# A change to a kernel

A Trainium2 kernel in raw Bass. Each change is traced through the code before it is run; then its result is given, and at the end why.

## The inputs

From the reference program:

~~~python
kernel_name = 'mk_gnn_ffn_d1_gnn_r8_c108a9'
~~~

The reference program's inputs, by name, type and shape:

~~~text
x: float32 [6250, 256]
src: int32 [206250]
dst: int32 [206250]
L0_gnn_W_heads: float32 [8, 64, 256]
L0_gnn_b_heads: float32 [8, 64]
L0_gnn_a_heads: float32 [8, 128]
L0_gnn_g_heads: float32 [8, 64]
L0_gnn_beta_heads: float32 [8, 64]
L0_gnn_W_out: float32 [256, 512]
L0_gnn_b_out: float32 [256]
L0_gnn_a_out: float32 [512]
L0_gnn_g_out: float32 [256]
L0_gnn_beta_out: float32 [256]
L0_ffn_router_w: float32 [8, 256]
L0_ffn_w1: float32 [8, 256, 256]
L0_ffn_b1: float32 [8, 256]
L0_ffn_w2: float32 [8, 256, 256]
L0_ffn_b2: float32 [8, 256]
~~~

## The kernel

This version passes the check below. Parts that the changes do not touch are left out, as marked.

~~~python
import concourse.bass as bass
from concourse import mybir
from contextlib import ExitStack
FP32 = mybir.dt.float32
BF16 = mybir.dt.bfloat16
FP16 = mybir.dt.float16
I32 = mybir.dt.int32
U16 = mybir.dt.uint16
U32 = mybir.dt.uint32
ALU = mybir.AluOpType
ACT = mybir.ActivationFunctionType
AX = mybir.AxisListType
P = 128
NODES = 6250
FEAT = 256
HEADS = 8
HDIM = 64
# ... lines 18 to 23 left out
BLOCKS = NODES // NB
# ... lines 25 to 29 left out
PARTS = 6
PCOLS = ECOLS // PARTS
assert PARTS * PCOLS == ECOLS
PART_TILES = (EP * PCOLS + 2 * (P - 1) * BLOCKS) // P
GROUP = 4
RUN = 2
PER = GROUP // RUN
assert PER * RUN == GROUP
MOST_RUNS = (EDGES + RUN * P * BLOCKS) // (RUN * P)
MOST_TILES = MOST_RUNS * RUN
LANE_GROUPS = 2
STEPS = -(-MOST_TILES // (GROUP * LANE_GROUPS)) * GROUP * LANE_GROUPS
COLS = -(-STEPS // P) * P
RUNS = STEPS // RUN
GROUPS = STEPS // GROUP
LANE_RING = 2
LANE_CHUNKS = GROUPS // LANE_GROUPS
assert LANE_CHUNKS * LANE_GROUPS == GROUPS
PIECES = 3
SCORE_AHEAD = 3
ENTRIES = GROUPS + SCORE_AHEAD
DST_LOW = 1024
# ... lines 52 to 59 stand in the diff
ROW1 = HD + HEADS
ROW2 = FEAT + 4
class Chain:
    def __init__(self, eng, sem, base=0):
        self.eng, self.sem, self.base, self.n = eng, sem, base, 0
    def mark(self, ins):
        ins.then_inc(self.sem, 1)
        self.n += 1
    def wait(self):
        self.eng.wait_ge(self.sem, self.base + self.n)
def hold(eng, sem, value, scratch):
    eng.wait_ge(sem, value)
    eng.sem_inc(scratch, 1)
def column(ap, width):
    return ap.unsqueeze(2).to_broadcast([ap.shape[0], ap.shape[1], width])
def middle(ap, count):
    return ap.unsqueeze(1).to_broadcast([ap.shape[0], count, ap.shape[1]])
class Stage:
    def __init__(self, nc, ctx, sems, name):
        self.nc, self.ctx, self.sems, self.name = nc, ctx, sems, name
    def sb(self, name, shape, dt=FP32):
        return self.ctx.enter_context(self.nc.sbuf_tensor(f"{self.name}_{name}", shape, dt))
    def ps(self, name, shape, dt=FP32):
        return self.ctx.enter_context(self.nc.psum_tensor(f"{self.name}_{name}", shape, dt))
    def sem(self, name):
        return self.sems.enter_context(self.nc.semaphore(f"{self.name}_{name}"))
    def block(self):
        return self.ctx.enter_context(self.nc.Block())
def constants(nc, ctx, sems):
    st = Stage(nc, ctx, sems, "const")
# ... lines 90 to 96 left out
    with ExitStack() as inner:
        block = inner.enter_context(nc.Block())
        @block.gpsimd
        def _(pool):
            nc.gpsimd.memset(k["ident"][:, :], 0.0).then_inc(zeroed, 1)
            nc.gpsimd.memset(k["eps"][:, :], LN_EPS)
            nc.gpsimd.iota(k["iota"][:, :], pattern=[[1, P]], base=0, channel_multiplier=0,
                           allow_small_or_imprecise_dtypes=True)
            nc.gpsimd.iota(k["iota_p"][:, :], pattern=[[0, 1]], base=0, channel_multiplier=1,
                           allow_small_or_imprecise_dtypes=True)
            pool.wait_ge(zeroed, 1)
            nc.gpsimd.affine_select(out=k["ident"][:, :], in_=k["ident"][:, :], compare_op=ALU.not_equal,
                                    fill=1.0, base=0, pattern=[[-1, P]], channel_multiplier=1).then_inc(counted, 1)
    return k
def project_heads(nc, sems, k, x, w_heads, b_heads, a_heads, table1, s_src1):
    with ExitStack() as ctx:
        st = Stage(nc, ctx, sems, "proj")
# ... lines 114 to 129 left out
        ps_t = st.ps("ps_t", [P, 2, 512])
        ps_h = st.ps("ps_h", [P, 2, 512])
        ps_s = st.ps("ps_s", [P, 2, 512])
# ... lines 133 to 136 left out
        w_turned, w_kept, wa_made, wa_kept = (st.sem(n) for n in ("w_turned", "w_kept", "wa_made", "wa_kept"))
# ... lines 138 to 141 left out
        block = st.block()
# ... lines 143 to 146 left out
        @block.sync
        def _(sp):
# ... lines 149 to 155 left out
            for h in range(HEADS):
                at = slice(h % 2 * HDIM, h % 2 * HDIM + HDIM)
                for side in range(2):
                    column_of = side * HEADS + h
                    sp.dma_start(a_cols[at, h // 2, column_of:column_of + 1],
# ... lines 161 to 164 left out
            def chunk(c):
                last = isinstance(c, int)
                for b in range(CHUNK_BLOCKS):
                    sp.wait_ge(rows_made, c * CHUNK_BLOCKS + b + 1)
                    first = c * (CHUNK_BLOCKS * NB) + b * NB
                    at = slice(first, first + NB) if last else bass.ds(first, NB)
                    sp.dma_start(table1[at, :], rows[0:NB, b % 2, :]).then_inc(stored[b % 2], 16)
# ... lines 172 to 174 left out
        @block.gpsimd
# ... lines 176 to 183 left out
        @block.vector
        def _(dve):
# ... lines 186 to 190 left out
            def chunk(c):
# ... lines 192 to 207 left out
                for b in range(CHUNK_BLOCKS):
# ... lines 209 to 211 left out
                    nc.vector.tensor_tensor(rows[0:NB, b % 2, 0:HD], ps_h[0:NB, b % 2, :], b_row[0:NB, :], ALU.add)
                    nc.vector.tensor_tensor(rows[0:NB, b % 2, HD:ROW1], ps_s[0:NB, b % 2, HEADS:2 * HEADS],
                                            ba_row[0:NB, HEADS:2 * HEADS], ALU.add)
                    at = g if last else bass.ds(g, 1)
                    out = s_src1[0:NB, at, :] if last else s_src1[0:NB, at, :].rearrange("p o h -> p (o h)")
# ... lines 217 to 220 left out
        @block.scalar
        def _(act):
            act.wait_ge(w_turned, 1)
            for f in range(FEAT // P):
                nc.scalar.activation(w_t[:, f, :], ps_h[:, f, :], ACT.Copy).then_inc(w_kept, 1)
# ... lines 226 to 228 left out
            nc.scalar.activation(ba_row[:, :], ps_t[:, 0, 0:2 * HEADS], ACT.Copy).then_inc(wa_kept, 1)
            def chunk(c):
# ... lines 231 to 235 left out
                for b in range(CHUNK_BLOCKS):
                    g = c * CHUNK_BLOCKS + b
                    act.wait_ge(turned, g + 1)
                    nc.scalar.activation(normed_t[:, b % 2, :, :],
                                         ps_t[:, b % 2, 0:FEAT // P * NB].rearrange("p (f n) -> p f n", n=NB),
                                         ACT.Copy).then_inc(turn_kept, 1)
            both(act, chunk)
        @block.tensor
        def _(pe):
            pe.wait_ge(w_loaded, 16)
            for f in range(FEAT // P):
                for q in range(HD // P):
                    ins = nc.tensor.transpose(ps_h[:, f, q * P:(q + 1) * P], w_rows[:, q, f * P:(f + 1) * P], k["ident"][:, :])
# ... lines 249 to 255 left out
            for q in range(HD // P):
                ins = nc.tensor.matmul(ps_t[:, 0, 0:2 * HEADS], b_wide[:, q, :], a_cols[:, q, :],
                                       start=q == 0, stop=q == HD // P - 1)
            ins.then_inc(wa_made, 1)
            pe.wait_ge(w_kept, FEAT // P)
            pe.wait_ge(wa_kept, 1)
            def chunk(c):
                pe.wait_ge(is_normed, c + 1)
                def turn(b):
                    for f in range(FEAT // P):
                        ins = nc.tensor.transpose(ps_t[:, b % 2, f * NB:(f + 1) * NB], normed[0:NB, b, f * P:(f + 1) * P],
                                                  k["ident"][0:NB, 0:NB])
                    ins.then_inc(turned, 1)
                turn(0)
                for b in range(CHUNK_BLOCKS):
# ... lines 271 to 274 left out
                    if b + 1 < CHUNK_BLOCKS:
                        turn(b + 1)
                    for f in range(FEAT // P):
                        nc.tensor.matmul(ps_h[0:NB, b % 2, :], normed_t[:, b % 2, f, :], w_t[:, f, :],
# ... lines 279 to 284 left out
def sort_edges(nc, sems, k, src, dst, node_of, local_of, step_info, first_row, lane_rows):
    with ExitStack() as ctx:
        st = Stage(nc, ctx, sems, "sort")
# ... lines 288 to 297 left out
        before = st.sb("before", [P, P])
# ... lines 299 to 335 left out
        SLOTS = 5
        COLUMNS = 25
        assert PCOLS % COLUMNS == 0 and COLUMNS % SLOTS == 0
        SCALED = (1, 3, 4)
# ... lines 340 to 350 left out
        def later(row, rows, dt):
            at = member_all[:, row * 2 * COLS:(row + rows) * 2 * COLS]
            return at.bitcast(dt).rearrange("p (r s) -> p r s", r=rows)
# ... lines 354 to 356 left out
        nowhere = goes_to[0:1, 0, 0:RUNS]
        lane_t = st.sb("lane_t", [P, COLS // P, P], BF16)
        block_row = st.sb("block_row", [1, RUNS + 2])
        bank_row = part_i[0:1, 0:RUNS].bitcast(FP32)
# ... lines 361 to 365 left out
        ps_a, ps_b = st.ps("ps_a", [P, 2, 512]), st.ps("ps_b", [P, 2, 512])
        ps_c, ps_d = st.ps("ps_c", [P, 2, 512]), st.ps("ps_d", [P, 2, 512])
        ps_r = [ps_b[:, 0, :], ps_b[:, 1, :], ps_c[:, 0, :], ps_c[:, 1, :]]
        block = st.block()
        @block.sync
# ... lines 371 to 376 left out
        @block.gpsimd
        def _(pool):
# ... lines 379 to 383 left out
            nc.gpsimd.memset(run_each[:, :], float(RUN)).then_inc(s["zeroed"], 1)
# ... lines 385 to 389 left out
            nc.gpsimd.iota(count_tiles[:, :], pattern=[[1, COLS]], base=0, channel_multiplier=0, **exact)
            nc.gpsimd.iota(count_tiles_h[:, :], pattern=[[1, PART_TILES]], base=0, channel_multiplier=0, **exact)
            nc.gpsimd.iota(lanes_h[:, :], pattern=[[1, P]], base=0, channel_multiplier=0, **exact)
            pool.wait_ge(s["zeroed"], 5)
            nc.gpsimd.affine_select(out=before[:, :], in_=before[:, :], compare_op=ALU.is_gt, fill=0.0, base=0,
                                    pattern=[[1, P]], channel_multiplier=-1)
            nc.gpsimd.affine_select(out=step_back[:, :], in_=k["ident"][:, :], compare_op=ALU.not_equal, fill=-1.0,
                                    base=-1, pattern=[[1, P]], channel_multiplier=-1)
            nc.gpsimd.affine_select(out=one_column[:, :], in_=one_column[:, :], compare_op=ALU.not_equal, fill=1.0,
                                    base=-P, pattern=[[1, 2 * P]], channel_multiplier=0)
            nc.gpsimd.affine_select(out=one_each[:, :], in_=one_each[:, :], compare_op=ALU.is_gt, fill=0.0,
                                    base=BLOCKS, pattern=[[0, 1]], channel_multiplier=-1)
            nc.gpsimd.affine_select(out=run_each[:, :], in_=run_each[:, :], compare_op=ALU.is_gt, fill=0.0,
                                    base=BLOCKS, pattern=[[0, 1]], channel_multiplier=-1)
            nc.gpsimd.affine_select(out=far[:, :], in_=far[:, :], compare_op=ALU.not_equal, fill=NOWHERE,
                                    base=-BLOCKS, pattern=[[0, 1]], channel_multiplier=1).then_inc(s["shaped"], 1)
            pool.wait_ge(s["route_used"], PARTS * TB)
            nc.gpsimd.iota(nowhere[:, :], pattern=[[0, RUNS // NOWHERES], [1, NOWHERES]], base=BLOCKS, channel_multiplier=0, **exact)\
                .then_inc(s["shaped"], 1)
        @block.vector
        def _(dve):
# ... lines 411 to 421 left out
            seq.mark(nc.vector.tensor_scalar(high[:, :], high[:, :], MAGIC, None, ALU.add))
            seq.wait()
            seq.mark(nc.vector.tensor_scalar(key[:, :], high[:, :], -MAGIC, None, ALU.add))
            seq.wait()
            seq.mark(nc.vector.tensor_scalar(high[:, :], high[:, :], -MAGIC, -float(NB), ALU.add, ALU.mult))
            seq.wait()
            seq.mark(nc.vector.scalar_tensor_tensor(high[:, :], low[:, :], float(P), high[:, :], ALU.add, ALU.add))
            seq.wait()
            seq.mark(nc.vector.scalar_tensor_tensor(high[:, :], scratch_i[:, :], float(P), high[:, :], ALU.mult, ALU.add))
# ... lines 431 to 435 left out
            for part in range(PARTS):
# ... lines 437 to 454 left out
                seq.mark(nc.vector.scalar_tensor_tensor(count_i[:, :], upto[:, PCOLS - 1:PCOLS], float(P - 1), first_edge[:, :],
# ... lines 456 to 464 left out
                seq.mark(nc.vector.scalar_tensor_tensor(first_edge[:, :], first_tile[:, part:part + 1], float(P), first_edge[:, :],
# ... lines 466 to 469 left out
                seq.mark(nc.vector.tensor_scalar(total[:, :], upto[:, :], 1.0 / 512, MAGIC, ALU.mult, ALU.add))
                seq.wait()
                seq.mark(nc.vector.tensor_scalar(start[0:BLOCKS, :], total[0:BLOCKS, :], -MAGIC, 512.0, ALU.add, ALU.mult))
# ... lines 473 to 475 left out
                for b in range(BLOCKS):
                    turn = b + part * BLOCKS
                    dve.wait_ge(s["ranked"], turn + 1)
                    dve.wait_ge(s["rank_used"], turn + RANKS)
                    nc.vector.copy_predicated(place[:, part, :], member[:, b * PCOLS:(b + 1) * PCOLS].bitcast(U16),
                                              ps_r[b % RANKS][0:EP, 0:PCOLS]).then_inc(s["rank_used"], 1)
            seq.mark(nc.vector.tensor_scalar(count_i[:, :], done[:, :], float(RUN * P - 1), None, ALU.add))
# ... lines 483 to 485 left out
            seq.mark(nc.vector.scalar_tensor_tensor(tiles_all[:, :], count_i[:, :], float(RUN), run_each[:, :], ALU.mult, ALU.max))
# ... lines 487 to 490 left out
            seq.mark(nc.vector.scalar_tensor_tensor(size_key[:, :], tiles_all[:, :], float(P), k["iota_p"][:, :], ALU.mult, ALU.add))
# ... lines 492 to 513 left out
            nc.vector.tensor_scalar(first_row[:, :], ps_a[0:1, 1, 0:BLOCKS], float(NB), None, ALU.mult)
            for part in range(PARTS):
# ... lines 516 to 523 left out
                with dve.Fori(0, PCOLS // COLUMNS) as i:
                    for j in range(COLUMNS):
                        n = i * COLUMNS + j
                        slot = j % SLOTS
                        at = bass.ds(n, 1)
                        value_at = bass.ds(n + part * PCOLS, 1)
                        dve.wait_ge(s["slot_used"], n + part * PCOLS + 1)
                        if slot in SCALED:
                            nc.vector.tensor_scalar(plain_lane[:, SCALED.index(slot), :], lanes_h[:, :], lane[:, at], None,
                                                    ALU.is_equal).then_inc(s["lane_made"], 1)
                        else:
                            nc.vector.tensor_scalar(by_lane[:, slot, 0, :], lanes_h[:, :], lane[:, at], low[:, value_at],
                                                    ALU.is_equal, ALU.mult)
                            nc.vector.tensor_scalar(by_lane[:, slot, 1, :], lanes_h[:, :], lane[:, at], high[:, value_at],
                                                    ALU.is_equal, ALU.mult)
                        nc.vector.tensor_scalar(by_tile[:, slot, :], count_tiles_h[:, :], tile[:, at], None, ALU.is_equal)\
# ... lines 540 to 543 left out
                nc.vector.scalar_tensor_tensor(packed[:, :], high_sb[:, :], float(DST_LOW), ps_a[:, part % 2, 0:PART_TILES],
# ... lines 545 to 548 left out
                for t in range(TB):
                    n = part * TB + t
                    w = min(P, PART_TILES - t * P)
                    seq.mark(nc.vector.tensor_scalar(step_of[0:w, n:n + 1], ps_d[0:w, part % 2, t:t + 1], k["iota_p"][0:w, :],
                                                     float(t * P), ALU.add, ALU.add))
# ... lines 554 to 557 left out
                if n >= 2:
                    dve.wait_ge(s["route_used"], n - 1)
                nc.vector.tensor_scalar(goes_to[0:w, n % 2, :], count_tiles[0:w, :], step_of[0:w, n:n + 1], None,
                                        ALU.is_equal).then_inc(s["route_made"], 1)
            dve.wait_ge(s["route_used"], PARTS * TB)
            seq.mark(nc.vector.tensor_copy(final_i[:, 0:2 * QUARTER].rearrange("p (q t) -> p q t", q=2), ps_a[:, :, 0:QUARTER]))
            seq.mark(nc.vector.tensor_copy(final_i[:, 2 * QUARTER:].rearrange("p (q t) -> p q t", q=2), ps_b[:, :, 0:QUARTER]))
            seq.wait()
            seq.mark(nc.vector.tensor_scalar(part_i[:, :], final_i[:, :], 17, None, ALU.logical_shift_right))
            seq.mark(nc.vector.tensor_scalar(part2_i[:, :], final_i[:, :], DST_LOW - 1, None, ALU.bitwise_and))
            seq.wait()
            seq.mark(nc.vector.tensor_scalar(count_tiles[:, :], part_i[:, :], -1.0, 0.0, ALU.add, ALU.max))
            seq.wait()
            seq.mark(nc.vector.scalar_tensor_tensor(node_of[:, :], count_tiles[:, :], float(DST_LOW), part2_i[:, :],
                                                    ALU.mult, ALU.add))
            seq.wait()
            seq.mark(nc.vector.tensor_scalar(part2_i[:, :], final_i[:, :], 10, P - 1, ALU.logical_shift_right, ALU.bitwise_and))
            seq.mark(nc.vector.tensor_scalar(count_tiles[:, :], part_i[:, :], 0.0, NO_NODE, ALU.is_equal, ALU.mult))
            seq.wait()
            nc.vector.tensor_tensor(local_of[:, :], count_tiles[:, :], part2_i[:, :], ALU.add).then_inc(s["local_made"], 1)
            dve.wait_ge(s["block_known"], 4)
# ... lines 579 to 600 stand in the diff
            bank_of(blocks, for_pe(0, 0, SCORE_AHEAD), for_pe(96, 0, SCORE_AHEAD))
            seq.mark(nc.vector.tensor_scalar(here, blocks, 1.0, None, ALU.add))
            seq.wait()
            bank_of(here, for_pe(0, 1, SCORE_AHEAD), for_pe(96, 1, SCORE_AHEAD))
# ... lines 605 to 617 stand in the diff
                .then_inc(s["row_cleared"], 1)
            for part in range(PARTS):
                act.wait_ge(s["numbered"], part + 1)
                nc.scalar.activation(total[:, :], ps_d[:, 0, 0:PCOLS], ACT.Copy).then_inc(s["totals_out"], 1)
            act.wait_ge(s["step_made"], 1)
            act.wait_ge(s["row_cleared"], 1)
            ids = step_info[0:1, :].rearrange("p (e k r) -> p e k r", k=3, r=PER)
            EACH = QUARTER // GROUP
            for q in range(4):
                last_steps = (ps_c, ps_d)[q // 2][:, q % 2, 0:QUARTER].rearrange("p (g r j) -> p g r j", r=PER, j=RUN)[:, :, :, RUN - 1]
                n = min(EACH, GROUPS - q * EACH)
                nc.scalar.activation(ids[:, q * EACH:q * EACH + n, 2, :], last_steps[32:33, 0:n, :], ACT.Copy)
                at = slice(1 + q * EACH * PER, 1 + (q * EACH + n) * PER)
                nc.scalar.activation(block_row[:, at].rearrange("p (g r) -> p g r", r=PER), last_steps[0:1, 0:n, :], ACT.Copy, bias=-1.0)\
                    .then_inc(s["block_known"], 1)
            for part in range(PARTS):
                with act.Fori(0, PCOLS // COLUMNS) as i:
                    for j in range(COLUMNS):
                        if j % SLOTS in SCALED:
                            here, slot = SCALED.index(j % SLOTS), j % SLOTS
                            n = j // SLOTS * len(SCALED) + here
                            hold(act, s["lane_made"], i * PER_TURN + (part * SCALED_PART + n + 1), s["held_act"])
                            value_at = bass.ds(i * COLUMNS + (part * PCOLS + j), 1)
                            nc.scalar.activation(by_lane[:, slot, 0, :], plain_lane[:, here, :], ACT.Copy, scale=low[:, value_at])
                            nc.scalar.activation(by_lane[:, slot, 1, :], plain_lane[:, here, :], ACT.Copy,
# ... lines 643 to 653 left out
            for q, ps in enumerate((ps_c[:, 0, :], ps_c[:, 1, :], ps_d[:, 0, :], ps_d[:, 1, :])):
                n = min(4, COLS // P - 4 * q)
                nc.scalar.activation(lane_t[:, 4 * q:4 * q + n, :], ps[:, 0:n * P].rearrange("p (n l) -> p n l", l=P), ACT.Copy)\
                    .then_inc(s["lane_kept"], 1)
        @block.tensor
        def _(pe):
# ... lines 660 to 701 left out
            for part in range(PARTS):
# ... lines 703 to 705 left out
                both_numbers = [ps[:, part % 2, 0:PART_TILES] for ps in (ps_a, ps_b)]
                for ps in both_numbers:
                    nc.tensor.matmul(ps, zeros_h[:, 0:P], zeros_h[:, :], start=True, stop=False)
                with pe.Fori(0, PCOLS // COLUMNS) as i:
                    for j in range(COLUMNS):
# ... lines 711 to 715 left out
                        for number, ps in enumerate(both_numbers):
                            ins = nc.tensor.matmul(ps, by_lane[:, slot, number, :], by_tile[:, slot, :], start=False, stop=False)
                        ins.then_inc(s["slot_used"], 1)
                for ps in both_numbers:
                    ins = nc.tensor.matmul(ps, zeros_h[:, 0:P], zeros_h[:, :], start=False, stop=True)
# ... lines 721 to 752 left out
    def __init__(self, *works):
        self.works = [w for w in works if w is not None]
        self.due = [next(w, None) for w in self.works]
    def upto(self, step):
        while True:
            ready = [(d, n) for n, d in enumerate(self.due) if d is not None and (step is None or d <= step)]
            if not ready:
                return
            n = min(ready)[1]
            self.due[n] = next(self.works[n], None)
def done_by(rank):
    return STEPS if rank == BLOCKS - 1 else RUN * (MOST_RUNS * (rank + 1) // BLOCKS)
AHEAD = 2
TURN_AHEAD = 4
LATE = 4
EACH_TURN = {"zeroed": 1, "split": 4, "is_split": 1, "hot_made": GROUPS, "turn_made": GROUPS, "scored": GROUPS, "reduced": GROUPS,
             "added": GROUPS, "leaky": GROUPS, "is_weight": GROUPS, "brought": GROUPS, "ready": STEPS, "summed": RUNS, "taken": RUNS}
def aggregate(nc, sems, k, name, s, layer, table, row, width, heads, s_src, node_of, local_of, step_info, lane_rows, sums_of,
              beside, loads=()):
    with ExitStack() as ctx:
        st = Stage(nc, ctx, sems, name)
        by_row = heads > 1
# ... lines 775 to 780 stand in the diff
        lanes = st.sb("lanes", [P, LANE_RING, LANE_GROUPS * GROUP * P], BF16)
        pieces = st.sb("pieces", [P, BLOCKS, PIECES, heads], BF16)
        rest = hot[:, :, :, :].rearrange("p u j l -> p (u j l)")[:, 0:2 * BLOCKS * heads]\
            .rearrange("p (n b h) -> p n b h", b=BLOCKS, h=heads)
        score = st.sb("score", [P, 3, GROUP, heads])
        weight = st.sb("weight", [P, 3, GROUP, heads])
        zeros = st.sb("zeros", [P, P], BF16)
        banks = st.ps("banks", [P, SUM_BANKS * 512])
        ps_s = st.ps("ps_s", [P, 512])
        ps_k = st.ps("ps_k", [P, 512]) if by_row else None
        near = ps_k[:, 0:2 * GROUP * heads].rearrange("p (u j h) -> p u j h", u=2, h=heads) if by_row else None
        iota = ps_k[:, 512 - P:512] if by_row else k["iota"]
        base = {n: layer * count for n, count in EACH_TURN.items()}
        loaded = st.sem("loaded") if loads else None
        gathered = [st.sem(f"gathered{u}") for u in range(RING)]
        lanes_in = [st.sem(f"lanes_in{u}") for u in range(LANE_RING)]
        EACH = PIECES * heads
        ids_at = 0 if by_row else 96
        works = beside(ctx, s["taken"], loaded, len(loads))
        block = st.block()
        @block.sync
        def _(sp):
            extra = Beside(*(work() for work in works["sync"]))
            for n in range(LANE_CHUNKS):
                extra.upto((n - LANE_RING - 1) * LANE_GROUPS * GROUP)
                if n >= LANE_RING:
                    sp.wait_ge(s["turn_made"], base["turn_made"] + (n - LANE_RING + 1) * LANE_GROUPS)
                first, count = n * LANE_GROUPS * GROUP, LANE_GROUPS * GROUP
                sp.dma_start(lanes[:, n % LANE_RING, :],
                             lane_rows[first:first + count, :].rearrange("s l -> (s l)").partition_broadcast(P))\
                    .then_inc(lanes_in[n % LANE_RING], 16)
                if n == LANE_RING:
                    for there, here in loads:
                        sp.dma_start(there, here).then_inc(loaded, 16)
            extra.upto(None)
            if loads:
                sp.wait_ge(loaded, 16 * len(loads))
        @block.gpsimd
        def _(pool):
            for g in range(GROUPS):
                for j in range(GROUP):
                    step = g * GROUP + j
                    if g >= RING and j % RUN == 0:
                        pool.wait_ge(s["summed"], base["summed"] + (g - RING) * PER + j // RUN + 1)
                    nc.gpsimd.indirect_dma_start(
                        out=rows[:, g % RING, j, :], out_offset=None, in_=table[:, :],
# ... lines 827 to 833 stand in the diff
                     for v in found[PER:2 * PER]]
            return bank + place
        @block.vector
        def _(dve):
            seq = Chain(dve, s["split"], base["split"])
            extra = Beside(*(work() for work in works["vector"]))
            def make_turn(g):
                n, part = g // LANE_GROUPS, g % LANE_GROUPS
                dve.wait_ge(lanes_in[n % LANE_RING], 16 * (n // LANE_RING + 1))
                if g >= TURNS:
                    dve.wait_ge(s["scored"], base["scored"] + g - TURNS + 1)
                nc.vector.tensor_scalar(hot_t[:, g % TURNS, :],
                                        lanes[:, n % LANE_RING, part * GROUP * P:(part + 1) * GROUP * P],
                                        k["iota_p"][:, :], None, ALU.is_equal).then_inc(s["turn_made"], 1)
            def make_hot(g):
                if g >= HOTS:
                    dve.wait_ge(s["summed"], base["summed"] + (g - HOTS + 1) * PER)
                nc.vector.tensor_tensor(hot[:, g % HOTS, :, :], middle(iota[:, :], GROUP),
                                        column(local_of[:, g * GROUP:(g + 1) * GROUP], P), ALU.is_equal)\
                    .then_inc(s["hot_made"], 1)
            def reduce_pieces(g):
                dve.wait_ge(s["scored"], base["scored"] + g + 1)
# ... lines 856 to 858 left out
            def add_target(g):
                dve.wait_ge(gathered[g % RING], (g // RING + 1) * 16 * GROUP)
                dve.wait_ge(s["reduced"], base["reduced"] + g + 1)
                nc.vector.tensor_tensor(score[:, g % 3, :, :], score[:, g % 3, :, :],
                                        rows[:, g % RING, :, width:width + heads], ALU.add).then_inc(s["added"], 1)
            def make_leaky(g):
                dve.wait_ge(s["added"], base["added"] + g + 1)
# ... lines 866 to 888 left out
            dve.wait_ge(s["is_split"], base["is_split"] + 1)
# ... lines 890 to 897 left out
            for g in range(GROUPS):
                dve.wait_ge(s["is_weight"], base["is_weight"] + g + 1)
                if not by_row and g >= HOTS:
                    dve.wait_ge(s["summed"], base["summed"] + (g - HOTS + 1) * PER)
# ... lines 902 to 905 left out
                if by_row:
                    dve.wait_ge(s["brought"], base["brought"] + g + 1)
# ... lines 908 to 917 left out
                    make_turn(g + TURN_AHEAD)
                extra.upto(g * GROUP + 2)
                weigh(g, 3)
                if by_row and g + AHEAD < GROUPS:
                    make_hot(g + AHEAD)
                extra.upto(g * GROUP + 3)
            extra.upto(None)
        @block.scalar
        def _(act):
            def make_weight(g):
                act.wait_ge(s["leaky"], base["leaky"] + g + 1)
                nc.scalar.activation(weight[:, g % 3, :, :], score[:, g % 3, :, :], ACT.Exp, scale=-1.0)\
                    .then_inc(s["is_weight"], 1)
            extra = Beside(*(work() for work in works["scalar"]))
            act.preload_act_table_set(EXP_SET)
            for g in range(AHEAD):
                make_weight(g)
            for g in range(GROUPS):
                info = flush_info(g, mybir.EngineType.Activation)
                for j in range(GROUP):
                    step, run, r = g * GROUP + j, g * PER + j // RUN, j // RUN
                    if j % RUN == RUN - 1:
                        bank, place = info[r], info[PER + r]
                        act.wait_ge(s["summed"], base["summed"] + run + 1)
                        nc.scalar.activation(sums_of[:, bass.ds(place * width, width)], banks[:, bass.ds(bank, width)], ACT.Copy)\
                            .then_inc(s["taken"], 1)
                    if j == 1 and g + AHEAD < GROUPS:
                        make_weight(g + AHEAD)
                    extra.upto(step)
            extra.upto(None)
        @block.tensor
        def _(pe):
            pe.wait_ge(s["zeroed"], base["zeroed"] + 1)
            for b in range(SUM_BANKS):
                for q in range(4):
                    nc.tensor.matmul(banks[:, b * 512 + q * P:b * 512 + (q + 1) * P], zeros[:, :], zeros[:, :], start=True, stop=True)
            pe.wait_ge(s["is_split"], base["is_split"] + 1)
            def source_scores(g, block):
                pe.wait_ge(s["turn_made"], base["turn_made"] + g + 1)
                if g >= 1:
                    pe.wait_ge(s["reduced"], base["reduced"] + g)
                flat = pieces[:, :, :, :].rearrange("p b c h -> p (b c h)")
                for j in range(GROUP):
                    ins = nc.tensor.matmul(ps_s[:, j * EACH:(j + 1) * EACH], hot_t[:, g % TURNS, j * P:(j + 1) * P],
                                           flat[:, bass.ds(block[j // RUN] * EACH, EACH)], start=True, stop=True)
                ins.then_inc(s["scored"], 1)
            def values(first, count):
                _, found = nc.values_load_multi_w_load_instructions(
                    step_info[ids_at:ids_at + 1, first:first + count], engines=(mybir.EngineType.PE,), min_val=0,
                    max_val=(SUM_BANKS - 1) * 512, skip_runtime_bounds_check_because="the sort writes them within bounds")
                return found
            def block_ids(found):
                return [nc.s_assert_within(v, 0, BLOCKS - 1, skip_runtime_bounds_check_because="a block") for v in found]
            extra = Beside(*(work() for work in works["tensor"]))
            for g in range(SCORE_AHEAD):
                source_scores(g, block_ids(values(g * 3 * PER + 2 * PER, PER)))
            for g in range(GROUPS):
                ahead = g + SCORE_AHEAD < GROUPS
                info = values((g + SCORE_AHEAD) * 3 * PER, (3 if ahead else 2) * PER)
                if by_row:
                    pe.wait_ge(s["hot_made"], base["hot_made"] + g + 1)
                for j in range(GROUP):
                    step, run, r = g * GROUP + j, g * PER + j // RUN, j // RUN
                    if j % RUN == 0:
                        if run >= SUM_BANKS - 1:
                            pe.wait_ge(s["taken"], base["taken"] + run - SUM_BANKS + 2)
                        nc.tensor.matmul(banks[:, bass.ds(info[PER + r], 2)], zeros[:, :], zeros[:, 0:2],
                                         start=True, stop=True, skip_group_check=True)
                    pe.wait_ge(s["ready"], base["ready"] + step + 1)
                    ins = nc.tensor.matmul(banks[:, bass.ds(info[r], width)], hot[:, g % HOTS, j, :], rows[:, g % RING, j, 0:width],
                                           start=False, stop=True, skip_group_check=True)
                    if j % RUN == RUN - 1:
                        ins.then_inc(s["summed"], 1)
                    if j == 1 and ahead:
                        source_scores(g + SCORE_AHEAD, block_ids(info[2 * PER:]))
                    extra.upto(step)
            extra.upto(None)
def project_out(nc, ctx, sems, k, taken, sums1, g_heads, beta_heads, w_out, b_out, a_out, first_row, table2, s_src2):
    st = Stage(nc, ctx, sems, "mid")
    OUT = FEAT + 2
    RQ, KQ = FEAT // P, HD // P
    FRONT = KQ * NB
    work = st.sb("work", [P, RQ, HD])
    normed, powers = work[0:NB, 0, :], work[:, 1, 0:FRONT].rearrange("p (q n) -> p q n", n=NB)
    w_t = st.sb("w_t", [P, KQ, OUT])
    a_cols = st.sb("a_cols", [P, RQ, 2])
    b_col = st.sb("b_col", [P, RQ])
    g_col, beta_col = st.sb("g_col", [P, KQ]), st.sb("beta_col", [P, KQ])
    b_row = st.sb("b_row", [P, OUT])
    rows = st.sb("rows", [P, ROW2])
    b_wide, ones = rows[:, 0:RQ * P].rearrange("p (r o) -> p r o", o=P), rows[:, 0:P]
# ... lines 1009 to 1015 stand in the diff
    s = {n: st.sem(n) for n in names.split()}
    def sync():
        sp = nc.sync
        yield 0
        sp.dma_start(work[:, :, :], w_out.rearrange("(q p) f -> p q f", p=P)).then_inc(s["w_loaded"], 16)
        for side in range(2):
            part = a_out[(1 - side) * FEAT:(2 - side) * FEAT]
            sp.dma_start(a_cols[:, :, side], part.rearrange("(q p) -> p q", p=P), allow_slow_non_contiguous=True)\
                .then_inc(s["w_loaded"], 16)
        yield 4
        sp.dma_start(b_col[:, :], b_out.rearrange("(q p) -> p q", p=P), allow_slow_non_contiguous=True).then_inc(s["b_loaded"], 16)
        sp.dma_start(b_row[:, 0:FEAT], b_out.partition_broadcast(P)).then_inc(s["b_loaded"], 16)
        for to, part in ((g_col, g_heads), (beta_col, beta_heads)):
            sp.dma_start(to[:, :], part.rearrange("h d -> (h d)").rearrange("(q p) -> p q", p=P), allow_slow_non_contiguous=True)\
                .then_inc(s["g_loaded"], 16)
        for rank in range(BLOCKS):
            yield done_by(rank) + LATE + 25
            sp.wait_ge(s["rows_made"], rank + 1)
            _, (first,) = nc.values_load_multi_w_load_instructions(
                first_row[:, rank:rank + 1], engines=(mybir.EngineType.SP,), min_val=0, max_val=NODES - NB,
                skip_runtime_bounds_check_because="the sort writes them within bounds")
# ... lines 1037 to 1039 left out
    def vector():
        dve, seq = nc.vector, Chain(nc.vector, s["vec"])
# ... lines 1042 to 1051 left out
        seq.mark(dve.tensor_tensor(b_row[:, 0:FEAT], b_row[:, 0:FEAT], ps_h[:, 0:FEAT], ALU.subtract))
        seq.mark(dve.tensor_copy(b_row[:, FEAT:OUT], ps_u[:, 2 * KQ:2 * KQ + 2]))
        seq.wait()
        seq.mark(dve.memset(rows[:, FEAT + 1:ROW2], 0.0))
        dve.tensor_tensor(b_row[:, FEAT:OUT], b_row[:, FEAT:OUT], ps_h[:, FEAT:OUT], ALU.subtract).then_inc(s["row_known"], 1)
        dve.wait_ge(s["row_known"], 1)
        seq.wait()
        for rank in range(BLOCKS):
            done = done_by(rank) + LATE
            yield done + 3
            dve.wait_ge(taken, done_by(rank) // RUN)
# ... lines 1063 to 1096 left out
            dve.tensor_tensor(rows[0:NB, 0:FEAT + 1], ps_h[0:NB, 0:FEAT + 1], b_row[0:NB, 0:FEAT + 1], ALU.add)
            dve.tensor_tensor(s_src2[0:NB, rank:rank + 1], ps_h[0:NB, FEAT + 1:OUT], b_row[0:NB, FEAT + 1:OUT], ALU.add)\
                .then_inc(s["rows_made"], 1)
    def scalar():
        act, seq = nc.scalar, Chain(nc.scalar, s["act_seq"])
        yield 14
        act.wait_ge(s["w_turned"], 1)
        act.activation(w_t[:, 0:2, 0:FEAT], ps_t[:, :].rearrange("p (q o) -> p q o", o=FEAT), ACT.Copy).then_inc(s["w_kept"], 1)
        yield 15
        act.activation(w_t[:, 2:4, 0:FEAT], ps_h[:, :].rearrange("p (q o) -> p q o", o=FEAT), ACT.Copy).then_inc(s["w_kept"], 1)
        yield 20
        act.wait_ge(s["wa_made"], 1)
        act.activation(w_t[:, :, FEAT:OUT], ps_u[:, 0:2 * KQ].rearrange("p (q o) -> p q o", o=2), ACT.Copy).then_inc(s["wa_kept"], 1)
# ... lines 1110 to 1124 left out
                for h in range(part * HEADS // 2, (part + 1) * HEADS // 2):
                    ins = act.activation(normed[:, h * HDIM:(h + 1) * HDIM], sums1[0:NB, rank * HD + h * HDIM:rank * HD + (h + 1) * HDIM],
                                         ACT.Identity, bias=bias[:, h:h + 1], scale=scale[:, h:h + 1])
                ins.then_inc(s["is_normed"], 1)
            for q in range(KQ):
                yield done + 13 + q
                act.wait_ge(s["turned"], rank + 1)
                if rank:
                    act.wait_ge(s["products"], rank)
                act.activation(powers[:, q, :], by_q[:, q, :], ACT.Exp, bias=beta_col[:, q:q + 1], scale=g_col[:, q:q + 1])
                ins = act.activation(by_q[:, q, :], by_q[:, q, :], ACT.Relu, bias=beta_col[:, q:q + 1], scale=g_col[:, q:q + 1])
            ins.then_inc(s["is_power"], 1)
    def tensor():
        pe = nc.tensor
        yield 10
        pe.wait_ge(s["w_loaded"], 48)
        for q in range(KQ):
            if q == 2:
                yield 11
            for r in range(RQ):
                at = q % 2 * FEAT + r * P
# ... lines 1146 to 1151 stand in the diff
        yield 17
        pe.wait_ge(s["widened"], 2)
        for r in range(RQ):
            ins = pe.matmul(ps_u[:, 2 * KQ:2 * KQ + 2], b_wide[:, r, :], a_cols[:, r, :], start=r == 0, stop=r == RQ - 1)
        ins.then_inc(s["wa_made"], 1)
        yield 23
        pe.wait_ge(s["w_kept"], 2)
        pe.wait_ge(s["wa_kept"], 1)
        pe.wait_ge(s["ones_made"], 1)
        for q in range(KQ):
            ins = pe.matmul(ps_h[:, 0:OUT], ones, w_t[:, q, :], start=q == 0, stop=q == KQ - 1)
        ins.then_inc(s["row_made"], 1)
        for rank in range(BLOCKS):
            done = done_by(rank) + LATE
            yield done + 11
# ... lines 1167 to 1172 stand in the diff
            for q in range(KQ):
                yield done + 19 + q
                pe.wait_ge(s["is_elu"], rank + 1)
                if rank:
                    pe.wait_ge(s["rows_made"], rank)
                else:
                    pe.wait_ge(s["row_known"], 1)
                ins = pe.matmul(ps_h[0:NB, 0:OUT], powers[:, q, :], w_t[:, q, :], start=q == 0, stop=q == KQ - 1)
            ins.then_inc(s["products"], 1)
    return {"sync": [sync], "vector": [vector], "scalar": [scalar], "tensor": [tensor]}
def experts(nc, ctx, sems, k, taken, loaded, weights_loaded, sums2, x, g_out, beta_out, router_w, w1_sb, b1, w2_sb, b2, first_row, out):
    st = Stage(nc, ctx, sems, "moe")
    KQ = FEAT // P
    PAIRS, PAIR = BLOCKS // 2, 2 * NB
    LAST_EXPERT = PAIRS * EXPERTS - 1
    x_raw = st.sb("x_raw", [NB, 2, 2, FEAT])
    given, power, first, tokens = (st.sb(n, [NB, 2, FEAT]) for n in ("given", "power", "first", "tokens"))
    result = st.sb("result", [NB, 2, 2, FEAT])
    tokens_t = st.sb("tokens_t", [P, 2, KQ, PAIR])
    hidden = st.sb("hidden", [P, 4, KQ, PAIR])
    g_row, beta_row = st.sb("g_row", [NB, FEAT]), st.sb("beta_row", [NB, FEAT])
# ... lines 1194 to 1200 left out
        st.sb(n, [NB, 1]) for n in ("root_1", "root_2", "newton", "scale_1", "scale_2", "more", "less"))
# ... lines 1202 to 1207 left out
    ps_h = st.ps("ps_h", [P, 2, 512])
    ps_y, ps_x = st.ps("ps_y", [P, 512]), st.ps("ps_x", [P, 512])
    hidden_ps = ps_h[:, :, 0:KQ * PAIR].rearrange("p b (u n) -> p b u n", n=PAIR)
# ... lines 1211 to 1224 left out
    def first_node(rank):
        _, (node,) = nc.values_load_multi_w_load_instructions(
            first_row[:, rank:rank + 1], engines=(mybir.EngineType.SP,), min_val=0, max_val=NODES - NB,
# ... lines 1228 to 1258 left out
    def front_vector():
        dve, seq = nc.vector, Chain(nc.vector, s["vec"])
# ... lines 1261 to 1269 left out
        for rank in range(BLOCKS):
# ... lines 1271 to 1273 left out
            dve.wait_ge(taken, RUNS + done_by(rank) // RUN)
# ... lines 1275 to 1347 left out
            here = combine[:, pair % 2, :, :]
            seq.mark(dve.tensor_tensor(here, pick[:, 0, :, :], pick[:, 1, :, :], ALU.add))
            seq.wait()
            dve.tensor_tensor(here, here, column(share[:, :], EXPERTS), ALU.mult).then_inc(s["combined"], 1)
    def body_vector():
        dve = nc.vector
        for pair in range(PAIRS):
            here = result[:, pair % 2, :, :]
            for e in range(-1, EXPERTS):
# ... lines 1357 to 1359 left out
                if e < 0:
                    dve.wait_ge(s["is_base"], 2 * (pair + 1))
                    dve.tensor_tensor(here, sums_ps, here, ALU.add).then_inc(s["sums_used"], 1)
                else:
                    dve.wait_ge(s["combined"], pair + 1)
                    dve.wait_ge(s["sums_used"], use)
                    for h in range(2):
                        ins = dve.scalar_tensor_tensor(here[:, h, :], sums_ps[:, h, :], combine[:, pair % 2, h, e:e + 1], here[:, h, :],
                                                       ALU.mult, ALU.add)
                    ins.then_inc(s["sums_used"], 1)
    def front_scalar():
        act, seq = nc.scalar, Chain(nc.scalar, s["act_seq"])
# ... lines 1372 to 1374 left out
        for rank in range(BLOCKS):
            done, pair, half = done_by(rank) + LATE, rank // 2, rank % 2
            for ready, root, spread, is_root, at in ((s["var_1"], root_1, spread_1, s["is_root_1"], 5), (s["var_2"], root_2, spread_2, s["is_root_2"], 14)):
                yield done + at
# ... lines 1379 to 1382 left out
                if at == 5:
# ... lines 1384 to 1491 left out
def build(nc, t):
    with ExitStack() as ctx, ExitStack() as sems:
# ... lines 1494 to 1498 left out
        step_info = shared.sb("step_info", [P, ENTRIES * 3 * PER], I32)
# ... lines 1500 to 1507 left out
        sort_edges(nc, sems, k, t["src"], t["dst"], node_of, local_of, step_info, first_row, lane_rows)
        agg = {n: shared.sem("agg_" + n) for n in EACH_TURN}
        with ExitStack() as heads:
            sums1 = heads.enter_context(nc.sbuf_tensor("sums1", [P, (BLOCKS + NOWHERES) * HD], FP32))
            def project(inner, taken, loaded, count):
                return project_out(nc, inner, sems, k, taken, sums1, gnn["g_heads"], gnn["beta_heads"], gnn["W_out"], gnn["b_out"],
                                   gnn["a_out"], first_row, table2, s_src2)
            aggregate(nc, sems, k, "heads", agg, 0, table1, ROW1, HD, HEADS, s_src1,
                      node_of, local_of, step_info, lane_rows, sums1, project)
        late = Stage(nc, ctx, sems, "late")
        sums2 = late.sb("sums2", [P, (BLOCKS + NOWHERES) * FEAT])
# ... lines 1519 to 1522 left out
        def mix(inner, taken, loaded, count):
            return experts(nc, inner, sems, k, taken, loaded, count, sums2, t["x"], gnn["g_out"], gnn["beta_out"], ffn["router_w"],
                           w1_sb, ffn["b1"], w2_sb, ffn["b2"], first_row, t["out"])
        aggregate(nc, sems, k, "out", agg, 1, table2, ROW2, FEAT, 1, s_src2[:, :].unsqueeze(2), node_of, local_of, step_info, lane_rows,
                  sums2, mix, loads)
def kernel(**inputs):
    import numpy as np
    import concourse.bacc as bacc
    from concourse.bass_utils import run_bass_kernel_spmd as run
# ... lines 1532 to 1538 left out
    return run(nc, [arrays], core_ids=[0]).results[0]["out"]
~~~

## The check

Each version is built for the chip and then run in the instruction-level simulator with its race detector on. The run must end, and the outputs must be finite and agree with the reference within bounds. A version can fail by a data race, a semaphore race, a deadlock, NaN or inf, wrong values, a read of memory that it has not written, or a refusal by the build. The simulator fills memory that was never written with NaN and refuses most reads of bytes that still belong to an earlier tile. The race detector takes semaphore waits and drains, with what follows from them, as order. Queue order serves between TensorE's matmuls and transposes, except in the row-tile case below; on another engine it does not order a compute instruction's write after an earlier compute instruction's read, whatever the distance. It also counts as data races, when nothing orders them, two engines on one PSUM bank and 32-partition quadrant, reads included; two matmuls from different row tiles of one tiling mode into one bank and quadrant; and two Pool instructions in which different Q7 cores both read or both write the same 16 partitions, the cores being counted from each operand's start partition. A wait on an engine's compute instruction covers its earlier compute instructions. Most reads of SBUF or PSUM bytes last written under another tensor's name are refused, padding included.

## Change 1, to the kernel above

~~~diff
--- before.py
+++ after.py
@@ -52,8 +52,9 @@
 MAGIC = 1.5 * 2.0 ** 23
 RUN_SHIFT = (RUN * P).bit_length() - 1
 assert 1 << RUN_SHIFT == RUN * P
-SUM_BANKS = 3
-NOWHERES = SUM_BANKS - 1
+BANKS_OF = (4, 3)
+NOWHERES = 2
+FLUSH_AT = (32, 64)
 NOWHERE = 100000.0
 NO_NODE = 1000.0
 EXP_SET = "natural_log_exp_and_others"
@@ -579,22 +580,23 @@
             dve.wait_ge(s["local_made"], 1)
             blocks = block_row[:, 1:RUNS + 1]
             last, here, turn = flags[:, 0, 0:RUNS], flags[:, 1, 0:RUNS], bank_row[:, :]
-            for_flush = step_info[32:33, 0:2 * RUNS].rearrange("p (g k r) -> p g k r", k=2, r=PER)
+            flush_rows = [step_info[at:at + 1, 0:2 * RUNS].rearrange("p (g k r) -> p g k r", k=2, r=PER) for at in FLUSH_AT]
             def for_pe(row, k, first):
                 every = step_info[row:row + 1, :].rearrange("p (e k r) -> p e k r", k=3, r=PER)
                 return every[:, first:first + GROUPS, k, :]
             def by_group(row):
                 return row.rearrange("p (g r) -> p g r", r=PER)
             def bank_of(block, *infos):
-                seq.mark(nc.vector.tensor_scalar(turn, block, -(SUM_BANKS - 1) / 2.0, 1.0 / SUM_BANKS, ALU.add, ALU.mult))
-                seq.wait()
-                seq.mark(nc.vector.tensor_scalar(turn, turn, MAGIC, None, ALU.add))
-                seq.wait()
-                seq.mark(nc.vector.tensor_scalar(turn, turn, -MAGIC, -float(SUM_BANKS), ALU.add, ALU.mult))
-                seq.wait()
-                seq.mark(nc.vector.tensor_tensor(turn, turn, block, ALU.add))
-                seq.wait()
-                for info in infos:
+                for banks, info in zip(BANKS_OF, infos):
+                    seq.wait()
+                    seq.mark(nc.vector.tensor_scalar(turn, block, -(banks - 1) / 2.0, 1.0 / banks, ALU.add, ALU.mult))
+                    seq.wait()
+                    seq.mark(nc.vector.tensor_scalar(turn, turn, MAGIC, None, ALU.add))
+                    seq.wait()
+                    seq.mark(nc.vector.tensor_scalar(turn, turn, -MAGIC, -float(banks), ALU.add, ALU.mult))
+                    seq.wait()
+                    seq.mark(nc.vector.tensor_tensor(turn, turn, block, ALU.add))
+                    seq.wait()
                     seq.mark(nc.vector.tensor_scalar(info, by_group(turn), 512.0, None, ALU.mult))
             seq.mark(nc.vector.tensor_tensor(last, blocks, block_row[:, 2:RUNS + 2], ALU.not_equal))
             seq.mark(nc.vector.tensor_copy(for_pe(96, 2, 0), by_group(blocks)))
@@ -605,13 +607,14 @@
             seq.wait()
             seq.mark(nc.vector.scalar_tensor_tensor(here, blocks, -1.0, last, ALU.add, ALU.add))
             seq.wait()
-            bank_of(here, for_flush[:, :, 0, :])
+            bank_of(here, *(row[:, :, 0, :] for row in flush_rows))
             dve.wait_ge(s["shaped"], 2)
             seq.mark(nc.vector.tensor_tensor(here, blocks, nowhere, ALU.subtract))
             seq.wait()
             seq.mark(nc.vector.tensor_tensor(here, here, last, ALU.mult))
             seq.wait()
-            seq.mark(nc.vector.tensor_tensor(for_flush[:, :, 1, :], by_group(here), by_group(nowhere), ALU.add))
+            for row in flush_rows:
+                seq.mark(nc.vector.tensor_tensor(row[:, :, 1, :], by_group(here), by_group(nowhere), ALU.add))
         @block.scalar
         def _(act):
             nc.scalar.activation(block_row[:, :], k["iota"][0:1, 0:1].to_broadcast([1, RUNS + 2]), ACT.Copy, bias=-1.0)\
@@ -775,6 +778,7 @@
         RING = 6
         HOTS = 3 if by_row else 2
         TURNS = 2
+        SUM_BANKS = BANKS_OF[layer]
         rows = st.sb("rows", [P, RING, GROUP, row])
         hot = st.sb("hot", [P, HOTS, GROUP, P])
         hot_t = st.sb("hot_t", [P, TURNS, GROUP * P], BF16)
@@ -827,7 +831,7 @@
                         in_offset=bass.IndirectOffsetOnAxis(ap=node_of[:, step:step + 1], axis=0)).then_inc(gathered[g % RING], 16)
         def flush_info(g, engine):
             _, found = nc.values_load_multi_w_load_instructions(
-                step_info[32:33, g * 2 * PER:(g + 1) * 2 * PER], engines=(engine,), min_val=0,
+                step_info[FLUSH_AT[layer]:FLUSH_AT[layer] + 1, g * 2 * PER:(g + 1) * 2 * PER], engines=(engine,), min_val=0,
                 max_val=SUM_BANKS * 512, skip_runtime_bounds_check_because="the sort writes them within bounds")
             bank = [nc.s_assert_within(v, 0, (SUM_BANKS - 1) * 512, skip_runtime_bounds_check_because="a bank") for v in found[0:PER]]
             place = [nc.s_assert_within(v, 0, BLOCKS + NOWHERES - 1, skip_runtime_bounds_check_because="a block or none")
@@ -1009,7 +1013,8 @@
     stats = st.sb("stats", [NB, HEADS, 6])
     mean, apart, within = (st.sb(n, [NB, HEADS]) for n in ("mean", "apart", "within"))
     root, newton, scale, bias = (st.sb(n, [NB, HEADS]) for n in ("root", "newton", "scale", "bias"))
-    ps_t, ps_h, ps_u = st.ps("ps_t", [P, 512]), st.ps("ps_h", [P, 512]), st.ps("ps_u", [P, 512])
+    ps_t, ps_h = st.ps("ps_t", [P, 512]), st.ps("ps_h", [P, 512])
+    ps_u = ps_t
     by_q = ps_t[:, 0:FRONT].rearrange("p (q n) -> p q n", n=NB)
     names = ("w_loaded b_loaded g_loaded widened ones_made w_turned w_kept wa_made wa_kept row_made row_known vec act_seq "
              "var_ready is_root scaled is_normed turned is_power is_elu products rows_made stored")
@@ -1146,6 +1151,7 @@
                 ins = pe.transpose((ps_t, ps_h)[q // 2][:, at:at + P], work[:, r, q * P:(q + 1) * P], k["ident"][:, :])
         ins.then_inc(s["w_turned"], 1)
         yield 16
+        pe.wait_ge(s["w_kept"], 1)
         for q in range(KQ):
             for r in range(RQ):
                 pe.matmul(ps_u[:, 2 * q:2 * q + 2], work[:, r, q * P:(q + 1) * P], a_cols[:, r, :], start=r == 0, stop=r == RQ - 1)
@@ -1167,6 +1173,8 @@
             pe.wait_ge(s["is_normed"], 2 * (rank + 1))
             if rank:
                 pe.wait_ge(s["is_elu"], rank)
+            else:
+                pe.wait_ge(s["row_known"], 1)
             for q in range(KQ):
                 ins = pe.transpose(by_q[:, q, :], normed[:, q * P:(q + 1) * P], k["ident"][0:NB, 0:NB])
             ins.then_inc(s["turned"], 1)
~~~

### Trace

1. Hunks in order.
 - Constants: `SUM_BANKS = 3` becomes `BANKS_OF = (4, 3)`, `NOWHERES` is a literal 2 (it was `SUM_BANKS - 1`), `FLUSH_AT = (32, 64)` is new.
 - `bank_of`: computes block modulo 4 and modulo 3 through `turn`, one per info, with a leading `seq.wait()`.
 - Flush rows: `step_info` partitions 32 and 64 get bank and place.
 - `aggregate`: local `SUM_BANKS = BANKS_OF[layer]`, used by the `banks` tensor, the PE gate and the value bounds.
 - `flush_info`: reads row `FLUSH_AT[layer]`.
 - `project_out`: `ps_u = ps_t`, a bank less.
 - PE in `project_out`: new waits `w_kept >= 1` and, for rank 0, `row_known >= 1`.

2. PSUM space. Layer 0: `banks` 4, `ps_s` 1, `ps_k` 1, `ps_t` and `ps_h` 2: 8 banks. Layer 1: `banks` 3, `ps_s` 1, no `ps_k`, experts' `ps_h` 2, `ps_y` and `ps_x` 2: 8 banks. Both fit the 8 banks per partition.

3. Does the modulo arithmetic hold for 4? Block 0: (0 - 1.5)/4 = -0.375, rounds to 0. Block 3: 0.375 rounds to 0, bank 3. Block 4: 0.625 rounds to 1, times -4, plus 4 gives 0. For a flush, `here` is blocks - 1 + last, so -1 for a non-last run of block 0: -0.625 rounds to -1, 4 - 1 = 3. Bounds are 0 to 3*512, matching `(SUM_BANKS - 1) * 512`. With 3, -1 gives bank 2. Correct.

4. Do rows and layers match? `for_pe(0, ...)` is the first info and takes 4; `ids_at = 0 if by_row else 96`, and layer 0 has `HEADS` 8, so row 0 goes with 4 banks. Row 96 takes 3. Flush row 32 takes 4, row 64 takes 3, and `FLUSH_AT[layer]` agrees. Row 64 is written by DVE for both k = 0 and k = 1 in the sort, before any aggregate. Partitions 32 and 64 are legal starts.

5. `turn` reuse: on the second pass `turn` is overwritten after the mark that read it. The leading `seq.wait()` and the per-step waits cover that read. `here` is rewritten after `bank_of(here, ...)`; its last reader, the first instruction of the second pass, is followed by `seq.wait()`. Ordered.

6. `ps_u` over `ps_t`. PE fills `ps_t` and `ps_h` with transposes, ACT copies `ps_t` and increments `w_kept` to 1 at step 14. PE at 16 waits `w_kept >= 1` and only then writes columns 0 to 7. Both `w_kept` increments come from ACT in order, and the other copy touches `ps_h`, another bank. ACT reads `ps_u[:, 0:2 * KQ]` after `wa_made`; PE waits `wa_kept` at 23. DVE reads columns 8 and 9, and its later instruction raises `row_known`. Rank 0's transposes into `by_q` wait `row_known >= 1`, which closes the DVE read. ACT's step 14 depends only on `w_turned` from PE's earlier steps, so the new wait makes no cycle. DVE's wait lines 1042 to 1051 are left out; the printed ones suffice for the new alias.

7. Does PE overwrite a bank still being flushed in layer 0? At run r >= 3, `taken >= run - 2` means flushes 0 to r-3 are done. PE writes banks of b and b+1 modulo 4. Flushes r-2 and r-1 may be open; they read their block if last, else the block before. With every block having at least one run (`run_each` in the max), r-2 in block b-2 must be last and reads b-2; r-2 in b-1 reads b-2 or b-1; r-2 in b non-last reads b-1. None equals b or b+1 modulo 4. PSUM reads are safe.

8. Now the destination of those flushes. ACT executes `nc.scalar.activation(sums_of[:, bass.ds(place * width, width)], ...)`. For a run that is not its block's last, place is `nowhere`, from the iota `[[0, RUNS // NOWHERES], [1, NOWHERES]]` with base `BLOCKS`: places `BLOCKS`, `BLOCKS`+1, `BLOCKS`, ... So run r and run r-2 write the same 512 columns of `sums1` on all partitions when neither is last. What orders those two ACT writes?

9. Before the change, flush r waited `summed >= r + 1`; PE had passed `taken >= run - 3 + 2 = r - 1` for run r, so flushes up to r-2 were complete. Two slots were exactly enough, which is what `NOWHERES = SUM_BANKS - 1` expressed. Now, with 4, the gate is `taken >= r - 2`: flushes up to r-3 only. Flush r-2 is outside it.

10. First trip. Run 2, in group 1: `if run >= SUM_BANKS - 1` is 2 >= 3, false, so PE does not wait on `taken` at all. Flush 0 writes place `BLOCKS`, flush 2 writes place `BLOCKS`. ACT between them: flush 0 at j=1, `make_weight(2)` waiting `leaky >= 3`, flush 1 at j=3, then flush 2 waiting `summed >= 3`. Middle trip, r = 20: `taken >= 18` covers flushes 0 to 17; flush 18 shares slot 0 and is not covered.

11. Could another chain cover flush r-2? Semaphore increments on ACT's compute instructions cover its earlier compute instructions, so consider `is_weight`. PE's run 2G waits `ready` for group G, and DVE's `ready` follows `is_weight` of G. `make_weight(G)` is issued in group G-2 after flush 2G-4. That covers only up to 2G-4, while 2G-2 is needed. For odd r = 2G+1 flush 2G-1 is needed and again only 2G-4 is covered. For run 2, `make_weight(1)` precedes the loop and covers nothing. `leaky`, `reduced` and `hot_made` stem from DVE and PE, not from a later `taken`. The `extra` scalar work starts at step 14, after run 2 at steps 4 and 5; DVE's `wait_ge(taken, ...)` is one per rank and also later. The ACT loop is printed whole, with no drain in it.

12. Are these writes real? `last` marks only the last run of a block, and lane copies over `ps_c` and `ps_d` quarters indicate `COLS` beyond 1536 steps, many runs for each block. `EDGES` is left out, but several non-last runs per block are expected, so block 0's runs 0 and 2 both go nowhere.

13. Does ACT's queue order serve? The check grants queue order between TensorE's matmuls and transposes, except in the row-tile case, and takes otherwise waits and drains. Strict FIFO in the Trainium skill's ScalarE queue does not show that an earlier instruction is complete when a later one issues; the skill's VectorE page says a same-engine read-after-write is not safe through the pipeline drain alone. The check's explicit sentence concerns a write after a read; a write after a write on ACT has only the general rule, under which nothing orders it. The discarded values themselves are never used, so values would stay right. Layer 1 keeps 3 banks and 2 slots, and is ordered.

14. Weighing: space, arithmetic, row selection, the `ps_u` alias and bank reuse close. The fourth bank in layer 0 lets flush r run ahead of the completion of flush r-2 with only two nowhere slots. The forecast is a data race between two ScalarE writes of the nowhere columns in `sums1`, expected early in the first aggregate. The remaining doubt is whether the detector counts two in-order ACT writes.

Verdict before the run: it fails with a data race (chance of passing: 16 in 100).

### Result

The version failed with a data race.

~~~text
RaceCondition: Single-core race (core 0)
WRITE(sums1) without proper synchronization with prior op WRITE(sums1) which is Activation instruction #2091, but this WRITE is only synchronized with Activation instructions through #2090.
Prior Instruction I-26549 : ACT Activation out=[dt.float32@sums1_set:R[Activation_tmp_26547][[26624, 128], [1, 512]]] in=[dt.float32@heads_banks_set:R[Activation_tmp_26541][[2048, 128], [1, 512]], 0, 1, 0] func=ActivationFunctionType.Copy  update:S[shared_agg_taken]++1
Current Instruction I-26584 : ACT Activation out=[dt.float32@sums1_set:R[Activation_tmp_26582][[26624, 128], [1, 512]]] in=[dt.float32@heads_banks_set:R[Activation_tmp_26576][[2048, 128], [1, 512]], 0, 1, 0] func=ActivationFunctionType.Copy  update:S[shared_agg_taken]++1
~~~

## Trying a fix

Steps 8 to 11 found this: I-26549 and I-26584 are flushes writing one nowhere slot of `sums1`; the second is synchronized only through #2090, just short of #2091. A wait on `taken` before each flush supplies the order without a larger `sums1`.

~~~diff
--- before.py
+++ after.py
@@ -944,4 +944,6 @@
                         bank, place = info[r], info[PER + r]
                         act.wait_ge(s["summed"], base["summed"] + run + 1)
+                        if run >= NOWHERES:
+                            act.wait_ge(s["taken"], base["taken"] + run - NOWHERES + 1)
                         nc.scalar.activation(sums_of[:, bass.ds(place * width, width)], banks[:, bass.ds(bank, width)], ACT.Copy)\
                             .then_inc(s["taken"], 1)
~~~

From run 2 on, flush r waits `taken >= base + r - 1`, which counts flushes 0 to r-2, the last user of its slot included. Those flushes stand earlier on ScalarE, so no deadlock can arise. Flush r-1 may add an uncounted increment, but `taken` is raised by ScalarE alone, in order, as under the existing PE wait. No memory is added. The main risk is a later fault of the `ps_u` alias or four banks that this one hid. Chance of passing: 86 in 100.

The patched version passed the check.

The run confirms that the added wait is enough and raises no second fault; the patched version was not run on a chip. It cures the fault by real order. Layer 0 gives up the overlap of flush r with flush r-2; in layer 1 the wait repeats PE's gate. That both writes hit a nowhere slot is inferred, as their offsets sit in registers. The `ps_u` alias passed too, not tested alone.

## Why change 1 failed

The rule comes from the check and the failing run: waits and drains give order, and ScalarE's queue gives none between two writes. Before the change PE's gate covered flushes 0 to r-2, and `NOWHERES = SUM_BANKS - 1` matched it exactly.

By the printed lines the fault concerns the checker only: `project_out` reads `sums1` at `rank * HD` with rank below `BLOCKS`, so the nowhere columns are discarded (not run; its lines 1063 to 1096 and 1110 to 1124 are left out).

The trace in hindsight. Steps 8 to 11 decided it; recounted, run 20 waits `taken >= 18`, which covers flushes 0 to 17. Step 5 is false where it calls "the first instruction of the second pass" the last reader of `here`: the fourth, `tensor_tensor(turn, turn, block, ALU.add)`, also reads it, and the `seq.wait()` after that one closes it. Steps 10 and 12 assumed several non-last runs per block with `EDGES` left out; the message supports two non-last flushes on one slot, but does not count the runs of a block. The result settles step 14's doubt: two in-order ScalarE writes do count as a race. The patched version leaves `NOWHERES` at 2 and ties its wait to that count.

To carry over. When a ring of buffers grows and its gate loosens, recount every other ring that relied on that gate, dump slots included: compare the uses that the gate still covers with the distance at which a slot is written again, and where the gate falls short look for another wait or add one.
